# Residual prefetch ring deepened, and the last output stores moved to another DMA queue

A Trainium2 kernel in raw Bass, reviewed for correctness before it was run.

## The reference

~~~python
import numpy as np
import jax
import jax.numpy as jnp
def _softmax(x, axis=-1):
    return jax.nn.softmax(x, axis=axis)
def _gelu(x):
    return jax.nn.gelu(x, approximate=True)
def _silu(x):
    return jax.nn.silu(x)
def _sigmoid(x):
    return jax.nn.sigmoid(x)
def _layernorm(x, axis=-1, eps=1e-5):
    m = jnp.mean(x, axis=axis, keepdims=True)
    v = jnp.var(x, axis=axis, keepdims=True)
    return (x - m) / jnp.sqrt(v + eps)
def _scatter_add(tgt, idx, src, axis=0):
    return tgt.at[idx].add(src)
def _segment_sum(src, seg, n):
    return jax.ops.segment_sum(src, seg, n)
kernel_name = 'mk_adj_resnorm_d2_adj_512_d5411a'
def setup_inputs(seed: int = 0):
    np.random.seed(seed)
    _w = jnp.asarray
    def _rec_inputs():
        import jax
        import jax.numpy as jnp
        _gk = jax.random.key(seed)
        x = -0.0002928 + 1 * jax.random.normal(jax.random.fold_in(_gk, 1), (4096, 512), jnp.float32)
        _a = jax.random.bernoulli(jax.random.fold_in(_gk, 2), 0.00390625, (4096, 4096))
        _a = jnp.logical_or(_a, jnp.swapaxes(_a, -1, -2))
        _a = jnp.logical_or(_a, jnp.eye(4096, dtype=bool))
        _af = _a.astype(jnp.float32)
        _af = _af * jax.random.uniform(jax.random.fold_in(_gk, 3), (4096, 4096), jnp.float32, 0.05, 5.41998)
        adj = _af
        return x, adj
    x, adj = _rec_inputs()
    def _L0_gnn_setup():
        import jax, jax.numpy as jnp
        import numpy as np
        N = 8192
        D = 512
        key = jax.random.key(seed)
        ks = jax.random.split(key, 6)
        s = 1.0 / np.sqrt(D)
        return {'x': jax.random.normal(ks[0], (N, D), jnp.float32), 'spatial_encoding': jax.random.normal(ks[1], (N, N), jnp.float32), 'edge_encoding': jax.random.normal(ks[2], (N, N), jnp.float32), 'Wq': jax.random.normal(ks[3], (D, D), jnp.float32) * s, 'bq': jnp.zeros((D,), jnp.float32), 'Wk': jax.random.normal(ks[4], (D, D), jnp.float32) * s, 'bk': jnp.zeros((D,), jnp.float32), 'Wv': jax.random.normal(ks[5], (D, D), jnp.float32) * s, 'bv': jnp.zeros((D,), jnp.float32)}
    _L0_gnn_all = _L0_gnn_setup()
    _L0_gnn_in = {k: v for k, v in _L0_gnn_all.items() if k in ('Wq', 'bq', 'Wk', 'bk', 'Wv', 'bv', )}
    del _L0_gnn_all
    def _L1_gnn_setup():
        import jax, jax.numpy as jnp
        import numpy as np
        N, NFEAT, NHID = (10000, 512, 128)
        key = jax.random.key(seed)
        k_x, k_adj, k_w1, k_b1, k_w2, k_b2 = jax.random.split(key, 6)
        x = jax.random.normal(k_x, (N, NFEAT), dtype=jnp.float32)
        adj = jax.random.uniform(k_adj, (N, N), dtype=jnp.float32)
        s1 = 1.0 / np.sqrt(NHID)
        s2 = 1.0 / np.sqrt(NFEAT)
        W1 = jax.random.uniform(k_w1, (NFEAT, NHID), minval=-s1, maxval=s1, dtype=jnp.float32)
        b1 = jax.random.uniform(k_b1, (NHID,), minval=-s1, maxval=s1, dtype=jnp.float32)
        W2 = jax.random.uniform(k_w2, (NHID, NFEAT), minval=-s2, maxval=s2, dtype=jnp.float32)
        b2 = jax.random.uniform(k_b2, (NFEAT,), minval=-s2, maxval=s2, dtype=jnp.float32)
        return {'x': x, 'adj': adj, 'W1': W1, 'b1': b1, 'W2': W2, 'b2': b2}
    _L1_gnn_all = _L1_gnn_setup()
    _L1_gnn_in = {k: v for k, v in _L1_gnn_all.items() if k in ('W1', 'b1', 'W2', 'b2', )}
    del _L1_gnn_all
    return {
        "x": x,
        "adj": adj,
        "L0_gnn_Wq": _L0_gnn_in["Wq"],
        "L0_gnn_bq": _L0_gnn_in["bq"],
        "L0_gnn_Wk": _L0_gnn_in["Wk"],
        "L0_gnn_bk": _L0_gnn_in["bk"],
        "L0_gnn_Wv": _L0_gnn_in["Wv"],
        "L0_gnn_bv": _L0_gnn_in["bv"],
        "L1_gnn_W1": _L1_gnn_in["W1"],
        "L1_gnn_b1": _L1_gnn_in["b1"],
        "L1_gnn_W2": _L1_gnn_in["W2"],
        "L1_gnn_b2": _L1_gnn_in["b2"],
    }
def reference(x, adj, L0_gnn_Wq, L0_gnn_bq, L0_gnn_Wk, L0_gnn_bk, L0_gnn_Wv, L0_gnn_bv, L1_gnn_W1, L1_gnn_b1, L1_gnn_W2, L1_gnn_b2):
    import jax
    import jax.numpy as jnp
    def _L0_gnn_ref(x, spatial_encoding, edge_encoding, Wq, bq, Wk, bk, Wv, bv):
        import jax, jax.numpy as jnp
        import numpy as np
        N = 8192
        D = 512
        q = x @ Wq.T + bq
        k = x @ Wk.T + bk
        v = x @ Wv.T + bv
        scale = 1.0 / jnp.sqrt(jnp.asarray(q.shape[-1], q.dtype))
        a = q @ k.T * scale + spatial_encoding + edge_encoding
        attn = jax.nn.softmax(a, axis=-1)
        return attn @ v
    def _L1_gnn_ref(x, adj, W1, b1, W2, b2):
        import jax, jax.numpy as jnp
        import numpy as np
        N, NFEAT, NHID = (10000, 512, 128)
        h = jax.nn.relu(adj @ (x @ W1) + b1)
        out = adj @ (h @ W2) + b2
        return out
    x = _layernorm(x + _L0_gnn_ref(x, adj, adj, L0_gnn_Wq, L0_gnn_bq, L0_gnn_Wk, L0_gnn_bk, L0_gnn_Wv, L0_gnn_bv), axis=-1)
    x = _layernorm(x + _L1_gnn_ref(x, adj, L1_gnn_W1, L1_gnn_b1, L1_gnn_W2, L1_gnn_b2), axis=-1)
    return x
_drawn_inputs = setup_inputs
def setup_inputs(seed=0):
    import zlib
    import numpy as np
    out = dict(_drawn_inputs(seed))
    spreads = {'L0_gnn_bq': (0.0, 0.396), 'L0_gnn_bk': (0.0, 2.0), 'L0_gnn_bv': (0.0, 0.1)}
    factors = {'L1_gnn_b1': 23.096, 'L1_gnn_b2': 64.0}
    for name, (base, spread) in spreads.items():
        noise = np.random.default_rng([zlib.crc32(name.encode()), seed]).standard_normal(out[name].shape)
        drawn = base * np.exp(spread * noise) if base else spread * noise
        out[name] = jnp.asarray(drawn.astype(out[name].dtype))
    for name, factor in factors.items():
        out[name] = (out[name] * factor).astype(out[name].dtype)
    return out
~~~

## The kernel before

This version passed the check below.

Parts that the change does not touch are left out, as marked.

~~~python
import math
from contextlib import ExitStack
import concourse.bass as bass
from concourse import mybir
F32 = mybir.dt.float32
F16 = mybir.dt.float16
BF16 = mybir.dt.bfloat16
U32 = mybir.dt.uint32
ALU = mybir.AluOpType
ACT = mybir.ActivationFunctionType
AX = mybir.AxisListType.X
ALL_MAX = bass.bass_isa.ReduceOp.max
P = 128
N, D, F = 4096, 512, 128
KD = D // P
NT = N // P
BANK = 512
XG = 4
XS = 4
X_FIRST = 2
FIRST = XG * X_FIRST
SP_GROUPS = 4
KB = N // BANK
NS = NT * KB
RING = 10
AR = 13
S_BANKS = 4
V_BANKS = 4
PT = 3
EXP_LAG = 9
LO_LAG = 10
ADJ_LAG = 9
LAG = 12
AHEAD = 3
STATS_AT, NORM_AT, X1_AT, XT_AT, Y_AT, YOUT_AT, RES_AT = 4, 5, 6, 6, 3, 4, 5
GT_AT = 3
EPS = 1e-5
TOP = 2.0 ** 13
TINY = 2.0 ** -40
EXP_BITS = 0x7F800000
LOGIT = 0.5 / math.sqrt(D)
P_UP = 2.0 ** 12
X1_UP = 2.0 ** 10
Y_DOWN = 2.0 ** -18
Z_DOWN = 2.0 ** -13
CW = BANK
NC = N // CW
TW = CW // P
NB = 2 * KB
HALVES = NC * NB
UNITS = NC * KB
SLOTS = 15
Z_RING = 2
O_RING = 4
LAST = NC - 1
ORDER = [[LAST] + list(range(LAST)), [LAST] + list(range(LAST))[::-1]]
KEYS = [list(range(KB)), ORDER[0]]
TAIL = NS - KB
OUT_AT = 1
Z_LO_AT = 2
W2_MAX_AT, W2_SCALE_AT, W2_HI_AT, W2_LO_AT = NB + 8, NB + 11, NB + 12, NB + 14
END = 2 * HALVES - NB
PIECES = ((0, 2), (2, 1), (3, 1))
PIECE_OF = [p for p, (_, count) in enumerate(PIECES) for _ in range(count)]
END_AT = {(0, 2): 24, (0, 4): 25, (0, 5): 26, (0, 7): 27, (1, 3): 28, (1, 6): 29, (2, 3): 30}
H_AT, H_OUT_AT = 4, 5
X1_LAST = 8
X1_EARLY = 7
TAIL_BUFFERS = (2, 0, 1) * 2 + (2, 0) + (3, 1, 2, 0) * 2
Y_EARLY = 3
O_AT = (4, 7, 10, 13)
STATS_DELAY, NORM_DELAY, STORE_DELAY = 1, 5, 6
Y_LAST = (11, 14)
ADJ_AT = (1, 2, 4, 5, 7, 8, 10, 11)
Y_DRAM = NT - 4
def batch(t):
    return 0 if t < FIRST else 1
def x_tiles_at(t):
    if t < FIRST - 3:
        return [t + XS + 1] if t + XS + 1 < FIRST else []
    if t <= FIRST:
        return {FIRST - 3: [FIRST, FIRST + 1], FIRST - 2: [FIRST + 2], FIRST - 1: [FIRST + 3],
                FIRST: [FIRST + 4, FIRST + 5]}[t]
    return [t + XS + 1] if t + XS + 1 < NT else []
def unit_plan():
    loads, holds, slot_of = [], {}, {}
# ... lines 87 to 100 left out
def p_buffers():
    buffers, before, last = [], [], {}
    for e in range(NS):
        b = e % 2 if e < TAIL - KB else TAIL_BUFFERS[e - (TAIL - KB)]
        buffers.append(b)
        before.append(last.get(b))
        last[b] = e
    return buffers, before
def output_plan(delay):
# ... lines 110 to 112 left out
    return at
def output_tile(n):
    return TW * ORDER[1][n // TW] + n % TW
def output_rows(n):
    t = output_tile(n)
    return slice(P * t, P * (t + 1))
def gnn_program(nc, x, adj, wq, bq, wk, bk, wv, bv, w1, b1, w2, b2, out, x1_dram, g_dram, at_dram, y_dram):
    with ExitStack() as ctx:
        def sb(name, shape, dt):
            return ctx.enter_context(nc.sbuf_tensor(name, shape, dt))
        def sem(name):
            return ctx.enter_context(nc.semaphore(name))
# ... lines 125 to 175 left out
        v_hl = xv[:, :, :].bitcast(F16).rearrange("p t (two d) -> p t two d", two=2)
        psp = [tsp[:, i, :] for i in range(2)]
        p_places = psp + [gT[:, i, :] for i in range(2)]
        p_buffer, p_before = p_buffers()
        def p_split(e):
            return p_places[p_buffer[e]]
        asp = [tsp[:, 2 + i, :] for i in range(2)]
        pT = [tsp[:, 4 + i, :].rearrange("p (b n) -> p b n", n=P) for i in range(PT)]
        aT = [tsp[:, 7 + i, :] for i in range(2)]
        wq_raw, wk_raw, wv_raw = (adj_in[:, KD * i:KD * (i + 1), :] for i in range(3))
        w1_raw = adj_in[:, 12, :]
        wvT = flat(ring[:, 0:4, :]).bitcast(F16).rearrange("p (two k e) -> p two k e", two=2, k=KD)
        m_hl = flat(ring[:, 4:8, :]).bitcast(F16).rearrange("p (two k e) -> p two k e", two=2, k=KD)
        x_split = [ring[:, 8, :].bitcast(F16), ring[:, 9, :].bitcast(F16), x1s[:, :],
                   w1_hl[:, :, :].rearrange("p two n -> p (two n)")]
        g_out = [flat(tsp[:, 4 * i:4 * (i + 1), :]).rearrange("p (two k n) -> p two k n", two=2, k=KD) for i in range(2)]
        bv_row = x1T[:, :, :].rearrange("p b n -> p (b n)").bitcast(F32)
        c_row = xr[:, :]
        v_row = [tsp[:, 8, :].bitcast(F32), adj_in[:, 9, :]]
        g_row = [adj_in[:, 10 + i, :] for i in range(2)]
        unused = gT[:, 1, 0:D].bitcast(BF16)
        part_g, part_u = (tsp[:, 4 + i, :].bitcast(F32) for i in range(2))
        ones = tsp[:, 6, :].bitcast(F32)[:, 0:P]
        x_junk = tsp[:, 7, :].bitcast(mybir.dt.float8e4)
        y_hl = xT[:, 0:2, :, :, :].rearrange("p a b c n -> p (a b c n)").rearrange("p (t two f) -> p t two f", two=2, f=F)
        h_flat = flat(xv[:, 6 * TW:8 * TW, :]).bitcast(F16)
        h_hl = h_flat.rearrange("p (c two t f) -> p c two t f", c=NC, two=2, f=F)
        h_part = h_flat.rearrange("p (c two n) -> p c two n", c=NC, two=2)
        slots = [xT[:, 2 + i, :, :, :].rearrange("p b c n -> p (b c n)") for i in range(6)]
        slots += [flat(adj_in[:, 4 * i:4 * (i + 1), :]).bitcast(F16) for i in range(3)]
        slots += [flat(xv[:, TW * i:TW * (i + 1), :]).bitcast(F16) for i in range(6)]
        slots = [s.rearrange("p (r b n) -> p r b n", r=TW, n=P) for s in slots]
        assert len(slots) == SLOTS
        inv_h, inv_z = c_all, a_row
        ident = flat(junk[:, :, :]).bitcast(F32)[:, 0:P]
        hs = [ring[:, i, :] for i in range(2)]
        z_hl = [ring[:, 4 + i, :].bitcast(F16) for i in range(Z_RING)]
        w2_hl = ring[:, 8, :].bitcast(F16)
        w2_s, b2_row = ring[:, 6, :], ring[:, 7, :]
        o_row = [tsp[:, i, :].bitcast(F32) for i in range(O_RING)]
        x1_res = [tsp[:, O_RING + i, :].bitcast(F32) for i in range(O_RING)]
        bank = [ctx.enter_context(nc.psum_tensor(f"bank{i}", [P, BANK], F32)) for i in range(8)]
        m_bank = bank[0:4]
        v_bank = bank[4:4 + V_BANKS]
        wv_bank = bank[4:8]
        def queries_bank(n):
            return bank[n % 2] if n < NT - XG else bank[6 + n % 2]
        s_bank = bank[0:4]
        u_bank = bank[4:6]
        y_bank = bank[6]
        acc_bank = bank[0:2]
        o_bank = [bank[2], bank[3], bank[7]]
        end_bank = [bank[1], bank[4], bank[5]]
        at_bank = bank[2:4]
        ht_bank = bank[4:6]
        x1t_bank = bank[7]
# ... lines 232 to 241 left out
        d_ast = [sem(f"d_ast{i}") for i in range(2)]
        d_xr, d_x1, d_x1t = sem("d_xr"), sem("d_x1"), sem("d_x1t")
        d_y = [sem(f"d_y{i}") for i in range(2)]
        d_unit = [sem(f"d_unit{i}") for i in range(SLOTS)]
        d_res = [sem(f"d_res{i}") for i in range(O_RING)]
        d_out = [sem(f"d_out{i}") for i in range(O_RING)]
        p_wv, p_pre, p_v, p_g, p_qk, p_pv, p_y, p_adj, p_x1, p_unit, p_h, p_o, p_end = (
            sem("p_" + s) for s in "wv pre v g qk pv y adj x1 unit h o end".split())
        a_w2, v_w2, v_z, v_o = sem("a_w2"), sem("v_w2"), sem("v_z"), sem("v_o")
        a_bias, a_xs, a_wv, a_m, a_w1, a_xt, a_v, a_gf, a_g, a_sum_s, a_exp, a_p, a_ah, a_x1, a_y, a_hs, a_h, a_z, a_o = (
            sem("a_" + s) for s in "bias xs wv m w1 xt v gf g sum exp p ah x1 y hs h z o".split())
        v_st, v_part, v_sc, v_wv, v_gb, v_m, v_w1, v_sm, v_sx, v_xt, v_sv, v_sg, v_scales, v_c, v_vf, v_v, v_g = (
            sem("v_" + s) for s in "st part sc wv gb m w1 sm sx xt sv sg scales c vf v g".split())
        v_add, v_max, v_bias, v_rs, v_sa, v_p, v_al, v_r, v_var, v_x1, v_xl, v_y, v_sh, v_h, v_or, v_ovar, v_chain = (
            sem("v_" + s) for s in "add max bias rs sa p al r var x1 xl y sh h or ovar chain".split())
        g_ar, g_asum, g_rstd, g_res, g_norm, g_orstd, g_set, g_id = (
            sem("g_" + s) for s in "ar asum rstd res norm orstd set id".split())
        loads, holds = unit_plan()
        block = ctx.enter_context(nc.Block())
        @block.sync
        def _(sp):
# ... lines 263 to 319 left out
            load_gt(1)
            sp.dma_start(xr[:, :], x[0:P, :]).then_inc(d_xr, 16)
            sp.wait_ge(a_v, NT)
            sp.wait_ge(v_v, NT)
# ... lines 324 to 339 left out
            units_dram = at_dram.rearrange("(c r k) p n -> c k p r n", r=TW, k=KB)
            def load_y(kb):
                sp.wait_ge(p_qk, TAIL + 2)
                for i in range(2):
# ... lines 344 to 346 left out
            def load_first_unit(kb):
                if Y_EARLY <= kb < Y_DRAM // TW:
                    load_y(kb)
                if kb < 6:
                    sp.wait_ge(p_qk, TAIL + kb + 3)
                else:
                    sp.wait_ge(p_adj, 3 + 4 * (kb - 6))
                    sp.wait_ge(v_al, TAIL)
# ... lines 355 to 358 left out
            def load_unit(l):
# ... lines 360 to 362 left out
                elif slot == 8:
                    sp.wait_ge(p_adj, KB)
                    sp.wait_ge(v_al, TAIL)
                else:
                    sp.wait_ge(p_pv, TAIL + slot - 8)
                last = KB * (TW * ic + TW - 1) + kb
                sp.wait_ge(d_ast[last % 2], 16 * (last // 2 + 1))
                sp.dma_start(slots[slot].rearrange("p r b n -> p r (b n)"), units_dram[ic, kb]).then_inc(d_unit[slot], 16)
            def store_x1(j):
                sp.wait_ge(v_x1, j + 1)
                sp.dma_start(x1_dram[P * j:P * (j + 1), :], xr[:, :]).then_inc(d_x1, 16)
            def transpose_x1(j):
                sp.wait_ge(a_x1, j + 1)
                sp.wait_ge(v_xl, j + 1)
                if j >= 1:
                    sp.wait_ge(p_y, j)
                sp.dma_start_transpose(x1T[:, :, :], x1s[:, :]).then_inc(d_x1t, 16)
                if j + 1 < NT:
                    sp.wait_ge(d_x1, 16 * (j + 1))
                    sp.dma_start(xr[:, :], x[P * (j + 1):P * (j + 2), :]).then_inc(d_xr, 16)
            for s in range(NS + 1):
                r, kb = divmod(s, KB)
                e = s - LO_LAG
                if 0 <= e < NS:
                    transpose_p(e)
                if s == NS:
                    transpose_x1(NT - 3)
                    transpose_p(TAIL - 1)
                a = s - ADJ_LAG
                if 0 < a <= NS:
                    store_at(a - 1)
                if 0 <= a < TAIL:
                    transpose_adj(a)
                if s == 4:
                    store_g(NT // XG - 1)
                    for q in (10, 11):
                        load_adj(q)
                if 9 < s + AHEAD < NS and s + AHEAD >= 12:
                    q = s + AHEAD
                    if q == AR - 1:
                        sp.wait_ge(a_w1, 1)
                        sp.wait_ge(v_w1, 1)
                    if q >= AR:
                        sp.wait_ge(v_al, q - AR + 1)
                    load_adj(q)
                if 0 <= s - (NS - Y_EARLY) < Y_EARLY:
                    load_y(s - (NS - Y_EARLY))
                if kb == GT_AT and 1 <= r < NT - 1:
                    sp.wait_ge(p_qk, KB * r)
                    load_gt(r + 1)
                if s >= 2 * KB:
                    if kb == X1_AT:
                        store_x1(r - 2)
                    if kb == XT_AT + 1 and r < NT - 1:
                        transpose_x1(r - 2)
                if s >= 3 * KB and kb == RES_AT:
                    j = r - 3
                    if j < Y_DRAM:
                        sp.wait_ge(a_y, j + 1)
                        sp.wait_ge(v_y, j + 1)
                        sp.dma_start(y_dram[j], y_st[:, j % 2, :, :].rearrange("p two f -> p (two f)")).then_inc(d_y[j % 2], 16)
            for i in range(KB):
                transpose_p(TAIL + i)
                if i == 1:
                    store_at(TAIL - 1)
                if i == 3:
                    store_x1(NT - 2)
                if i == 6:
                    sp.wait_ge(p_x1, 1)
                    sp.wait_ge(d_x1, 16 * (NT - 1))
                    sp.dma_start(xr[:, :], x[P * (NT - 1):P * NT, :]).then_inc(d_xr, 16)
                if i % 2:
                    load_first_unit(i // 2)
            for kb in range(KB // 2, KB):
                load_first_unit(kb)
            for l in range(KB, KB + 2):
                load_unit(l)
            store_x1(NT - 1)
            sp.dma_start(w2_s, w2[:, :]).then_inc(d_late, 16)
            sp.dma_start(b2_row, b2.rearrange("(o d) -> o d", o=1).broadcast_to([P, D])).then_inc(d_late, 16)
            for l in range(KB + 2, len(loads)):
                load_unit(l)
        @block.tensor
        def _(pe):
            def product(dst, pairs):
                for i, (ah, al, bh, bl) in enumerate(pairs):
                    pe.matmul(dst, ah, bh, start=(i == 0), stop=False)
                    pe.matmul(dst, ah, bl, start=False, stop=False)
                    last = pe.matmul(dst, al, bh, start=False, stop=(i == len(pairs) - 1))
                return last
            def accumulate(dst, pairs):
                for i, (a, b) in enumerate(pairs):
                    last = pe.matmul(dst, a, b, start=(i == 0), stop=(i == len(pairs) - 1))
                return last
            def wv_transposes():
                pe.wait_ge(d_wv, 16)
                pe.wait_ge(g_id, 2)
                for j in range(KD):
# ... lines 461 to 569 left out
            def adj_transposes(kb):
                if kb == 0:
                    pe.wait_ge(g_id, 4)
                    pe.wait_ge(v_add, NS)
                if kb >= 2:
                    pe.wait_ge(v_al, TAIL + kb - 1)
# ... lines 576 to 593 left out
            def o_rows(n):
# ... lines 595 to 604 left out
                if n >= 3:
                    pe.wait_ge(v_or, n - 2)
                zh, zl = (z_hl[k % Z_RING][:, CW * part + P * i:CW * part + P * (i + 1)] for part in range(2))
                product(o_bank[n % 3][:, :], [(zh, zl, w2_hl[:, 0:D], w2_hl[:, D:2 * D])]).then_inc(p_o, 1)
            outputs = output_plan(0)
            for at in range(END):
# ... lines 611 to 671 left out
        def _(act):
# ... lines 673 to 752 left out
            def exponentials(e):
# ... lines 754 to 766 left out
                elif before is None:
                    act.wait_ge(p_qk, TAIL if p_buffer[e] == 2 else NS)
                else:
                    act.wait_ge(d_pt[before % PT], 16 * (before // PT + 1))
# ... lines 771 to 787 left out
            def x1_hi(r):
# ... lines 789 to 791 left out
                else:
                    for i in range(XS):
                        act.wait_ge(d_xt[i], 16 * len(range(i, NT, XS)))
                act.activation(x1s[:, 0:D], xr[:, :], ACT.Copy, scale=X1_UP).then_inc(a_x1, 1)
            def last_x1_hi(r):
                act.wait_ge(p_x1, r - (NT - 3))
# ... lines 798 to 808 left out
            absolute_sums(0)
            for s in range(NS + 1):
                r, kb = divmod(s, KB)
                if s < XG:
                    g_hi(NT - XG + s)
                e = s - EXP_LAG
                if 0 <= e < NS:
                    exponentials(e)
                if s + 1 < NS:
                    absolute_sums(s + 1)
                a = s - ADJ_LAG
# ... lines 820 to 837 left out
            def h_out(c):
                if c == 0:
                    act.wait_ge(v_sh, 1)
                    act.wait_ge(v_p, NS)
                act.wait_ge(p_unit, NB * (c + 1))
                if c >= 2:
                    act.wait_ge(p_h, c - 1)
                for i in range(TW):
                    n = TW * ORDER[0][c] + i
                    act.activation(hs[c % 2][:, P * i:P * (i + 1)], acc_bank[c % 2][:, P * i:P * (i + 1)], ACT.Relu,
                                   bias=col["b1_s"], scale=inv_h[:, n:n + 1]).then_inc(a_hs, 1)
            def h_hi(c):
                act.wait_ge(p_h, c + 1)
                act.activation(h_part[:, c, 0, :], ht_bank[c % 2][:, :], ACT.Copy).then_inc(a_h, 1)
            def o_normalise(n):
                act.wait_ge(g_orstd, n + 1)
                i = n % O_RING
                o = o_row[i]
                act.activation(o, o, ACT.Identity, bias=shift[:, i:i + 1], scale=rstd[:, i:i + 1]).then_inc(a_o, 1)
            def load_residual(n):
                act.dma_start(x1_res[n % O_RING], x1_dram[output_rows(n), :]).then_inc(d_res[n % O_RING], 16)
            def store_output(n):
                act.wait_ge(a_o, n + 1)
                act.dma_start(out[output_rows(n), :], o_row[n % O_RING]).then_inc(d_out[n % O_RING], 16)
                if n + O_RING < NT:
                    act.wait_ge(v_or, n + 1)
                    load_residual(n + O_RING)
            def z_out(n):
                act.wait_ge(p_unit, NB * (NC + n + 1))
                if n >= Z_RING:
                    act.wait_ge(p_o, TW * (n - Z_RING + 1))
                act.activation(z_hl[n % Z_RING][:, 0:CW], acc_bank[n % 2][:, :], ACT.Copy, scale=Z_DOWN).then_inc(a_z, 1)
            def z_end(piece):
                act.wait_ge(p_end, piece + 1)
                if piece == 0:
                    act.wait_ge(p_o, TW * (NC - Z_RING))
                first, count = PIECES[piece]
                act.activation(z_hl[(NC - 1) % Z_RING][:, P * first:P * (first + count)], end_bank[piece][:, 0:P * count],
                               ACT.Copy, scale=Z_DOWN).then_inc(a_z, 1)
            normed, stored = output_plan(NORM_DELAY), output_plan(STORE_DELAY)
            for at in range(END):
                n, b = divmod(at, NB)
# ... lines 880 to 882 left out
                if n >= 1 and b == OUT_AT:
                    if n <= NC:
                        h_out(n - 1)
                    else:
                        z_out(n - NC - 1)
                if 1 <= n <= NC and b == H_OUT_AT:
                    h_hi(n - 1)
                if at == W2_HI_AT:
                    act.wait_ge(v_w2, 2)
                    act.activation(w2_hl[:, 0:D], w2_s, ACT.Identity, scale=col["s_w2"]).then_inc(a_w2, 1)
                if conv == 1 and k == 0 and b == NB // 2:
                    act.wait_ge(d_x1, 16 * NT)
                    act.wait_ge(p_pv, NS)
                    for i in range(2):
                        act.wait_ge(d_ast[i], 16 * TAIL // 2)
                        act.wait_ge(d_at[i], 16 * TAIL // 2)
                    for tile in range(O_RING):
                        load_residual(tile)
                for tile in normed[at]:
                    o_normalise(tile)
                for tile in stored[at]:
                    store_output(tile)
            def finish(tile):
                o_normalise(tile)
                store_output(tile)
            for tile in range(NT - 2 * TW):
                if any(tile in stored[at] for at in range(END, 2 * HALVES)):
                    if any(tile in normed[at] for at in range(END, 2 * HALVES)):
                        o_normalise(tile)
                    store_output(tile)
                if tile == NT - 2 * TW - 2:
                    z_out(NC - 2)
            finish(24)
            finish(25)
            z_end(0)
            finish(26)
            finish(27)
            z_end(1)
            finish(28)
            finish(29)
            z_end(2)
            finish(30)
            act.wait_ge(v_o, 1)
            act.dma_start(out[output_rows(NT - 1), :], o_row[(NT - 1) % O_RING]).then_inc(d_out[(NT - 1) % O_RING], 16)
            for i in range(O_RING):
                act.wait_ge(d_out[i], 16 * (NT // O_RING))
        @block.vector
        def _(dve):
            chained = [0]
            def link(ins):
                chained[0] += 1
                ins.then_inc(v_chain, 1)
                dve.wait_ge(v_chain, chained[0])
            def abs_max(dst, src):
                return dve.tensor_reduce(dst, src, AX, ALU.max, apply_absolute_value=True)
            def power(dst, src):
                link(dve.tensor_scalar(dst, src, TINY, None, ALU.max))
                link(dve.tensor_scalar(dst.bitcast(U32), dst.bitcast(U32), EXP_BITS, None, ALU.bitwise_and))
            def scale_of(dst, power_of):
                link(dve.reciprocal(dst, power_of))
                return dve.tensor_scalar(dst, dst, TOP, None, ALU.mult)
            def minus_hi(dst, src, scale, hi):
                return dve.scalar_tensor_tensor(dst, src, scale, hi, ALU.mult, ALU.subtract)
            def partial(dst, rows, weight, e):
                if e == 0:
                    link(dve.tensor_scalar(dst, rows[:, 0, :], weight[:, 0:1], None, ALU.mult))
                elif e < KD - 1:
                    link(dve.scalar_tensor_tensor(dst, rows[:, e, :], weight[:, e:e + 1], dst, ALU.mult, ALU.add))
                else:
                    dve.scalar_tensor_tensor(dst, rows[:, e, :], weight[:, e:e + 1], dst, ALU.mult, ALU.add).then_inc(v_part, 1)
            def second_half_sum():
                dve.wait_ge(d_x[1], 16)
                link(dve.tensor_reduce(x_sum[:, 2:3], flat(xv[:, XG + XG // 2:2 * XG, :]), AX, ALU.add,
                                       apply_absolute_value=True))
            def wv_lo(k):
# ... lines 958 to 969 left out
            def v_scale(b):
                link(dve.tensor_scalar(col[f"k_v{b}"], col[f"e_x{b}"], col["e_wv"], 1 / TOP ** 2, ALU.mult, ALU.mult))
                link(dve.tensor_scalar(col["bound"], col[f"k_v{b}"], 4.0 * TOP ** 2, col["mx_bv"], ALU.mult, ALU.add))
                power(col[f"e_v{b}"], col["bound"])
                scale_of(col[f"s_v{b}"], col[f"e_v{b}"]).then_inc(v_sv, 1)
                dve.wait_ge(v_sv, b + 1)
            def g_scale(b):
                link(dve.tensor_scalar(col[f"k_g{b}"], col[f"e_x{b}"], col["e_m"], LOGIT / TOP ** 2, ALU.mult, ALU.mult))
                link(dve.tensor_scalar(col["bound"], col[f"k_g{b}"], 4.0 * TOP ** 2, col["mx_gb"], ALU.mult, ALU.add))
                power(col[f"e_g{b}"], col["bound"])
                link(scale_of(col[f"s_g{b}"], col[f"e_g{b}"]))
# ... lines 981 to 985 left out
            def v_full(t):
# ... lines 987 to 989 left out
                dve.scalar_tensor_tensor(v_row[t % 2], v_bank[t % V_BANKS][:, :], col[f"k_v{batch(t)}"], bv_row,
                                         ALU.mult, ALU.add).then_inc(v_vf, 1)
            def v_lo(t):
                dve.wait_ge(a_v, t + 1)
# ... lines 994 to 1012 left out
            link(dve.tensor_tensor(bqk[:, :], bq_c[:, :], bk_c[:, :], ALU.mult))
            dve.tensor_reduce(col["c0p"], bqk[:, :], AX, ALU.add).then_inc(v_part, 1)
            dve.wait_ge(v_sc, 1)
            wv_lo(0)
# ... lines 1017 to 1043 left out
            def query_bias(t):
                dve.wait_ge(d_x[t // XG], 16)
                dve.tensor_tensor_reduce(unused, xv[:, t, :], c_row, 1.0, 0.0, ALU.mult, ALU.add, c_all[:, t:t + 1]).then_inc(v_c, 1)
            xt_lo(XS)
            dve.wait_ge(a_bias, 1)
# ... lines 1049 to 1091 left out
            def add_adj(s):
# ... lines 1093 to 1097 left out
                dve.scalar_tensor_tensor(t, s_bank[s % S_BANKS][:, :], col[f"k_l{batch(s // KB)}{batch(TW * (s % KB))}"], adj_in[:, s % AR, :],
                                         ALU.mult, ALU.add).then_inc(v_add, 1)
            def row_max(s):
                r, kb = divmod(s, KB)
                dve.wait_ge(v_add, s + 1)
                if kb == 0 and r >= 2:
                    dve.wait_ge(v_bias, r - 1)
                dve.tensor_reduce(r_max[:, r % 2, kb:kb + 1], ring[:, s % RING, :], AX, ALU.max).then_inc(v_max, 1)
            def exp_bias(r):
                dve.wait_ge(v_max, KB * (r + 1))
# ... lines 1108 to 1113 left out
            def adj_sum(r):
                dve.wait_ge(a_sum_s, KB * (r + 1))
                dve.tensor_reduce(a_row[:, r:r + 1], a_sum[:, r % 2, :], AX, ALU.add).then_inc(v_rs, 1)
            def adj_scale(r):
                dve.wait_ge(g_asum, r + 1)
# ... lines 1119 to 1121 left out
            def p_lo(e):
                dve.wait_ge(a_p, e + 1)
                minus_hi(p_split(e)[:, BANK:2 * BANK], ring[:, e % RING, :], col[f"p_up{batch(TW * (e % KB))}"], p_split(e)[:, 0:BANK]).then_inc(v_p, 1)
            def adj_lo(a):
                r = a // KB
# ... lines 1127 to 1133 left out
            def attention_rows(r):
                dve.wait_ge(p_pv, KB * (r + 1))
                dve.wait_ge(a_exp, KB * (r + 1))
                dve.wait_ge(d_xr, 16 * (r + 1))
                link(dve.tensor_reduce(col["u0"], r_sum[:, r % 2, :], AX, ALU.add))
                link(dve.reciprocal(col["u1"], col["u0"]))
                link(dve.tensor_scalar(col["u0"], col["u1"], col["k_u"], None, ALU.mult))
                dve.scalar_tensor_tensor(xr[:, :], u_bank[r % 2][:, :], col["u0"], xr[:, :], ALU.mult, ALU.add).then_inc(v_r, 1)
                dve.wait_ge(v_r, r + 1)
                link(dve.bn_stats(bn[:, :], xr[:, :]))
                link(dve.bn_aggr(mv[:, 0, :], bn[:, :]))
                dve.tensor_scalar(veps[:, 0:1], mv[:, 0, 1:2], EPS, None, ALU.add).then_inc(v_var, 1)
            def normalise(r):
                dve.wait_ge(g_rstd, r + 1)
                dve.tensor_scalar(xr[:, :], xr[:, :], mv[:, 0, 0:1], rstd[:, 0:1], ALU.subtract, ALU.mult).then_inc(v_x1, 1)
            def x1_lo(r):
                dve.wait_ge(a_x1, r + 1)
                minus_hi(x1s[:, D:2 * D], xr[:, :], X1_UP, x1s[:, 0:D]).then_inc(v_xl, 1)
            def last_x1_lo(r):
                dve.wait_ge(a_x1, r + 1)
# ... lines 1154 to 1171 left out
            for s in range(NS + 1):
# ... lines 1173 to 1175 left out
                e = s - LO_LAG
                if 0 <= e < NS:
                    p_lo(e)
                if s < NS:
                    add_adj(s)
                    row_max(s)
# ... lines 1182 to 1209 left out
                    last_x1_lo(NT - 2)
            for kb in range(KB // 2, KB):
                last_adj_lo(kb)
            conv_scales()
            y_lo(NT - 2)
            attention_rows(NT - 1)
            normalise(NT - 1)
            last_x1_lo(NT - 1)
            def o_stats(n):
                i = n % O_RING
                o = o_row[i]
                dve.wait_ge(p_o, n + 1)
                dve.wait_ge(g_res, n + 1)
                if n >= O_RING:
                    dve.wait_ge(d_out[n % O_RING], 16 * (n // O_RING))
                dve.scalar_tensor_tensor(o, o_bank[n % 3][:, :], inv_o[:, output_tile(n):output_tile(n) + 1], x1_res[n % O_RING],
                                         ALU.mult, ALU.add).then_inc(v_or, 1)
                dve.wait_ge(v_or, n + 1)
                link(dve.bn_stats(bn[:, :], o))
                if n >= O_RING:
                    dve.wait_ge(g_orstd, n - O_RING + 1)
                link(dve.bn_aggr(mv[:, i, :], bn[:, :]))
                dve.tensor_scalar(veps[:, i:i + 1], mv[:, i, 1:2], EPS, None, ALU.add).then_inc(v_ovar, 1)
            def h_lo(c):
                dve.wait_ge(a_h, c + 1)
                dve.tensor_tensor(h_part[:, c, 1, :], ht_bank[c % 2][:, :], h_part[:, c, 0, :], ALU.subtract).then_inc(v_h, 1)
            def z_lo(n):
                dve.wait_ge(a_z, n + 1)
                minus_hi(z_hl[n % Z_RING][:, CW:2 * CW], acc_bank[n % 2][:, :], Z_DOWN, z_hl[n % Z_RING][:, 0:CW]).then_inc(v_z, 1)
            def z_end_lo(piece):
                first, count = PIECES[piece]
# ... lines 1241 to 1245 left out
            for at in range(END):
# ... lines 1247 to 1254 left out
                if at == W2_SCALE_AT:
# ... lines 1256 to 1258 left out
                    dve.wait_ge(v_w2, 2)
                    link(dve.tensor_scalar(inv_o[:, :], inv_z[:, :], col["e_w2"], 1 / (TOP * Z_DOWN), ALU.mult, ALU.mult))
                if at == W2_LO_AT:
                    dve.wait_ge(a_w2, 1)
                    minus_hi(w2_hl[:, D:2 * D], w2_s, col["s_w2"], w2_hl[:, 0:D]).then_inc(v_w2, 1)
                if n > NC and b == Z_LO_AT:
                    z_lo(n - NC - 1)
                for tile in measured[at]:
                    o_stats(tile)
            z_lo(NC - 2)
            o_stats(24)
# ... lines 1270 to 1280 left out
            dve.wait_ge(g_orstd, NT)
            dve.tensor_scalar(o_row[i], o_row[i], mv[:, i, 0:1], rstd[:, i:i + 1], ALU.subtract, ALU.mult).then_inc(v_o, 1)
        @block.gpsimd
        def _(pool):
# ... lines 1285 to 1302 left out
            pool.partition_all_reduce(col["mx_w1"], col["st_w1"], P, ALL_MAX).then_inc(g_ar, 1)
            pool.wait_ge(g_set, 2)
            for s in range(KB - 1, NS + 2 * KB):
                r, kb = divmod(s, KB)
                if kb == KB - 1 and r < NT:
                    pool.wait_ge(v_rs, r + 1)
                    pool.partition_all_reduce(a_all[:, r:r + 1], a_row[:, r:r + 1], P, ALL_MAX).then_inc(g_asum, 1)
                if s >= 2 * KB and kb == STATS_AT:
                    pool.wait_ge(v_var, r - 1)
                    pool.tensor_tensor(rstd[:, 0:1], veps[:, 0:1], col["minus_half"], ALU.pow).then_inc(g_rstd, 1)
                if s == NS:
                    pool.wait_ge(a_sum_s, NS)
                    identity(1)
            def residual(n):
                pool.wait_ge(d_res[n % O_RING], 16 * (n // O_RING + 1))
                pool.tensor_tensor(x1_res[n % O_RING], x1_res[n % O_RING], b2_row, ALU.add).then_inc(g_res, 1)
            pool.wait_ge(v_w2, 1)
            pool.partition_all_reduce(col["mx_w2"], col["st_w2"], P, ALL_MAX).then_inc(g_ar, 1)
            pool.wait_ge(d_late, 32)
            for n in range(3):
                residual(n)
            for n in range(NT - 1):
                i = n % O_RING
                pool.wait_ge(v_ovar, n + 1)
                if n >= O_RING:
                    pool.wait_ge(a_o, n - O_RING + 1)
                pool.tensor_tensor(minus_mean[:, i:i + 1], mv[:, i, 0:1], col["minus_one"], ALU.mult).then_inc(g_norm, 1)
                pool.tensor_tensor(rstd[:, i:i + 1], veps[:, i:i + 1], col["minus_half"], ALU.pow).then_inc(g_norm, 1)
                pool.wait_ge(g_norm, 2 * (n + 1))
                pool.tensor_tensor(shift[:, i:i + 1], minus_mean[:, i:i + 1], rstd[:, i:i + 1], ALU.mult).then_inc(g_orstd, 1)
                if n + 3 < NT:
                    residual(n + 3)
            i = (NT - 1) % O_RING
            pool.wait_ge(v_ovar, NT)
            pool.wait_ge(a_o, NT - O_RING)
            pool.tensor_tensor(rstd[:, i:i + 1], veps[:, i:i + 1], col["minus_half"], ALU.pow).then_inc(g_orstd, 1)
_INPUTS = ["x", "adj", "L0_gnn_Wq", "L0_gnn_bq", "L0_gnn_Wk", "L0_gnn_bk", "L0_gnn_Wv", "L0_gnn_bv",
           "L1_gnn_W1", "L1_gnn_b1", "L1_gnn_W2", "L1_gnn_b2"]
def kernel(**inputs):
    import numpy as np
    import concourse.bacc as bacc
    from concourse.bass_utils import run_bass_kernel_spmd
    nc = bacc.Bacc("TRN2", target_bir_lowering=False, num_devices=1)
    arrays = {f"in_{name}": np.ascontiguousarray(inputs[name]) for name in _INPUTS}
    args = [nc.dram_tensor(name, a.shape, mybir.dt.from_np(a.dtype), kind="ExternalInput").ap() for name, a in arrays.items()]
    out = nc.dram_tensor("out", (N, D), F32, kind="ExternalOutput").ap()
    x1_dram = nc.dram_tensor("x1_dram", (N, D), F32, kind="Internal").ap()
    g_dram = nc.dram_tensor("g_dram", (NT, P, 2 * KD * P), F16, kind="Internal").ap()
    at_dram = nc.dram_tensor("at_dram", (NS, P, 2 * BANK), F16, kind="Internal").ap()
    y_dram = nc.dram_tensor("y_dram", (NT, P, 2 * F), F16, kind="Internal").ap()
    gnn_program(nc, *args, out, x1_dram, g_dram, at_dram, y_dram)
    return run_bass_kernel_spmd(nc, [arrays], core_ids=[0]).results[0]["out"]
~~~

## The change

The second graph convolution ends by adding the stored residual rows, normalising them and writing 32 output tiles. The change gives the residual rows eight buffers instead of four, using rows of `tsp` and `ring` that are idle by then, so that each load is issued earlier and the bias add runs four tiles ahead. The stores of the last eight tiles and the last three residual loads move from the scalar queue to the sync queue, so the scalar engine only normalises and evacuates PSUM at the end. Near the end of the attention phase, the reload of `xr` and one `load_y` are issued after a transpose that is more urgent.

~~~diff
--- before.py
+++ after.py
@@ -51,8 +51,10 @@
 UNITS = NC * KB
 SLOTS = 15
 Z_RING = 2
 O_RING = 4
+R_RING = 8
+ENDS = NT - 2 * TW
 LAST = NC - 1
 ORDER = [[LAST] + list(range(LAST)), [LAST] + list(range(LAST))[::-1]]
 KEYS = [list(range(KB)), ORDER[0]]
 TAIL = NS - KB
@@ -212,9 +214,9 @@
         z_hl = [ring[:, 4 + i, :].bitcast(F16) for i in range(Z_RING)]
         w2_hl = ring[:, 8, :].bitcast(F16)
         w2_s, b2_row = ring[:, 6, :], ring[:, 7, :]
         o_row = [tsp[:, i, :].bitcast(F32) for i in range(O_RING)]
-        x1_res = [tsp[:, O_RING + i, :].bitcast(F32) for i in range(O_RING)]
+        x1_res = [tsp[:, O_RING + i, :].bitcast(F32) for i in range(5)] + [ring[:, i, :] for i in (2, 3, 9)]
         bank = [ctx.enter_context(nc.psum_tensor(f"bank{i}", [P, BANK], F32)) for i in range(8)]
         m_bank = bank[0:4]
         v_bank = bank[4:4 + V_BANKS]
         wv_bank = bank[4:8]
@@ -376,19 +378,21 @@
                 sp.wait_ge(v_xl, j + 1)
                 if j >= 1:
                     sp.wait_ge(p_y, j)
                 sp.dma_start_transpose(x1T[:, :, :], x1s[:, :]).then_inc(d_x1t, 16)
-                if j + 1 < NT:
-                    sp.wait_ge(d_x1, 16 * (j + 1))
-                    sp.dma_start(xr[:, :], x[P * (j + 1):P * (j + 2), :]).then_inc(d_xr, 16)
+            def load_xr(j):
+                sp.wait_ge(d_x1, 16 * j)
+                sp.dma_start(xr[:, :], x[P * j:P * (j + 1), :]).then_inc(d_xr, 16)
             for s in range(NS + 1):
                 r, kb = divmod(s, KB)
                 e = s - LO_LAG
                 if 0 <= e < NS:
                     transpose_p(e)
                 if s == NS:
                     transpose_x1(NT - 3)
                     transpose_p(TAIL - 1)
+                    load_xr(NT - 2)
+                    load_y(Y_EARLY - 1)
                 a = s - ADJ_LAG
                 if 0 < a <= NS:
                     store_at(a - 1)
                 if 0 <= a < TAIL:
@@ -404,9 +408,9 @@
                         sp.wait_ge(v_w1, 1)
                     if q >= AR:
                         sp.wait_ge(v_al, q - AR + 1)
                     load_adj(q)
-                if 0 <= s - (NS - Y_EARLY) < Y_EARLY:
+                if 0 <= s - (NS - Y_EARLY) < Y_EARLY - 1:
                     load_y(s - (NS - Y_EARLY))
                 if kb == GT_AT and 1 <= r < NT - 1:
                     sp.wait_ge(p_qk, KB * r)
                     load_gt(r + 1)
@@ -414,8 +418,9 @@
                     if kb == X1_AT:
                         store_x1(r - 2)
                     if kb == XT_AT + 1 and r < NT - 1:
                         transpose_x1(r - 2)
+                        load_xr(r - 1)
                 if s >= 3 * KB and kb == RES_AT:
                     j = r - 3
                     if j < Y_DRAM:
                         sp.wait_ge(a_y, j + 1)
@@ -428,10 +433,9 @@
                 if i == 3:
                     store_x1(NT - 2)
                 if i == 6:
                     sp.wait_ge(p_x1, 1)
-                    sp.wait_ge(d_x1, 16 * (NT - 1))
-                    sp.dma_start(xr[:, :], x[P * (NT - 1):P * NT, :]).then_inc(d_xr, 16)
+                    load_xr(NT - 1)
                 if i % 2:
                     load_first_unit(i // 2)
             for kb in range(KB // 2, KB):
                 load_first_unit(kb)
@@ -441,8 +445,20 @@
             sp.dma_start(w2_s, w2[:, :]).then_inc(d_late, 16)
             sp.dma_start(b2_row, b2.rearrange("(o d) -> o d", o=1).broadcast_to([P, D])).then_inc(d_late, 16)
             for l in range(KB + 2, len(loads)):
                 load_unit(l)
+            for n in range(ENDS, NT):
+                if n < NT - 1:
+                    sp.wait_ge(a_o, n + 1)
+                else:
+                    sp.wait_ge(v_o, 1)
+                sp.dma_start(out[output_rows(n), :], o_row[n % O_RING]).then_inc(d_out[n % O_RING], 16)
+                if n + 5 < NT:
+                    sp.wait_ge(v_or, n - 2)
+                    sp.wait_ge(g_res, n + 2)
+                    sp.dma_start(x1_res[(n + 5) % R_RING], x1_dram[output_rows(n + 5), :]).then_inc(d_res[(n + 5) % O_RING], 16)
+            for i in range(O_RING):
+                sp.wait_ge(d_out[i], 16 * (NT // O_RING))
         @block.tensor
         def _(pe):
             def product(dst, pairs):
                 for i, (ah, al, bh, bl) in enumerate(pairs):
@@ -854,15 +870,19 @@
                 i = n % O_RING
                 o = o_row[i]
                 act.activation(o, o, ACT.Identity, bias=shift[:, i:i + 1], scale=rstd[:, i:i + 1]).then_inc(a_o, 1)
             def load_residual(n):
-                act.dma_start(x1_res[n % O_RING], x1_dram[output_rows(n), :]).then_inc(d_res[n % O_RING], 16)
+                act.dma_start(x1_res[n % R_RING], x1_dram[output_rows(n), :]).then_inc(d_res[n % O_RING], 16)
             def store_output(n):
                 act.wait_ge(a_o, n + 1)
                 act.dma_start(out[output_rows(n), :], o_row[n % O_RING]).then_inc(d_out[n % O_RING], 16)
-                if n + O_RING < NT:
-                    act.wait_ge(v_or, n + 1)
-                    load_residual(n + O_RING)
+                if n == 0:
+                    act.wait_ge(g_res, 1)
+                    load_residual(O_RING)
+                act.wait_ge(g_res, n + 2)
+                if n >= 3:
+                    act.wait_ge(v_or, n - 2)
+                load_residual(n + 5)
             def z_out(n):
                 act.wait_ge(p_unit, NB * (NC + n + 1))
                 if n >= Z_RING:
                     act.wait_ge(p_o, TW * (n - Z_RING + 1))
@@ -901,32 +921,25 @@
                 for tile in normed[at]:
                     o_normalise(tile)
                 for tile in stored[at]:
                     store_output(tile)
-            def finish(tile):
-                o_normalise(tile)
-                store_output(tile)
             for tile in range(NT - 2 * TW):
                 if any(tile in stored[at] for at in range(END, 2 * HALVES)):
                     if any(tile in normed[at] for at in range(END, 2 * HALVES)):
                         o_normalise(tile)
                     store_output(tile)
                 if tile == NT - 2 * TW - 2:
                     z_out(NC - 2)
-            finish(24)
-            finish(25)
+            o_normalise(24)
+            o_normalise(25)
             z_end(0)
-            finish(26)
-            finish(27)
+            o_normalise(26)
+            o_normalise(27)
+            o_normalise(28)
             z_end(1)
-            finish(28)
-            finish(29)
+            o_normalise(29)
             z_end(2)
-            finish(30)
-            act.wait_ge(v_o, 1)
-            act.dma_start(out[output_rows(NT - 1), :], o_row[(NT - 1) % O_RING]).then_inc(d_out[(NT - 1) % O_RING], 16)
-            for i in range(O_RING):
-                act.wait_ge(d_out[i], 16 * (NT // O_RING))
+            o_normalise(30)
         @block.vector
         def _(dve):
             chained = [0]
             def link(ins):
@@ -1221,9 +1234,9 @@
                 dve.wait_ge(p_o, n + 1)
                 dve.wait_ge(g_res, n + 1)
                 if n >= O_RING:
                     dve.wait_ge(d_out[n % O_RING], 16 * (n // O_RING))
-                dve.scalar_tensor_tensor(o, o_bank[n % 3][:, :], inv_o[:, output_tile(n):output_tile(n) + 1], x1_res[n % O_RING],
+                dve.scalar_tensor_tensor(o, o_bank[n % 3][:, :], inv_o[:, output_tile(n):output_tile(n) + 1], x1_res[n % R_RING],
                                          ALU.mult, ALU.add).then_inc(v_or, 1)
                 dve.wait_ge(v_or, n + 1)
                 link(dve.bn_stats(bn[:, :], o))
                 if n >= O_RING:
@@ -1314,13 +1327,13 @@
                     pool.wait_ge(a_sum_s, NS)
                     identity(1)
             def residual(n):
                 pool.wait_ge(d_res[n % O_RING], 16 * (n // O_RING + 1))
-                pool.tensor_tensor(x1_res[n % O_RING], x1_res[n % O_RING], b2_row, ALU.add).then_inc(g_res, 1)
+                pool.tensor_tensor(x1_res[n % R_RING], x1_res[n % R_RING], b2_row, ALU.add).then_inc(g_res, 1)
             pool.wait_ge(v_w2, 1)
             pool.partition_all_reduce(col["mx_w2"], col["st_w2"], P, ALL_MAX).then_inc(g_ar, 1)
             pool.wait_ge(d_late, 32)
-            for n in range(3):
+            for n in range(O_RING):
                 residual(n)
             for n in range(NT - 1):
                 i = n % O_RING
                 pool.wait_ge(v_ovar, n + 1)
@@ -1329,10 +1342,10 @@
                 pool.tensor_tensor(minus_mean[:, i:i + 1], mv[:, i, 0:1], col["minus_one"], ALU.mult).then_inc(g_norm, 1)
                 pool.tensor_tensor(rstd[:, i:i + 1], veps[:, i:i + 1], col["minus_half"], ALU.pow).then_inc(g_norm, 1)
                 pool.wait_ge(g_norm, 2 * (n + 1))
                 pool.tensor_tensor(shift[:, i:i + 1], minus_mean[:, i:i + 1], rstd[:, i:i + 1], ALU.mult).then_inc(g_orstd, 1)
-                if n + 3 < NT:
-                    residual(n + 3)
+                if n + O_RING < NT:
+                    residual(n + O_RING)
             i = (NT - 1) % O_RING
             pool.wait_ge(v_ovar, NT)
             pool.wait_ge(a_o, NT - O_RING)
             pool.tensor_tensor(rstd[:, i:i + 1], veps[:, i:i + 1], col["minus_half"], ALU.pow).then_inc(g_orstd, 1)
~~~

## The check

The check is the build for the chip, then a run in the instruction-level simulator with its race detector on. The run must end, and the outputs must be finite and agree with the reference within bounds. The ways it can end:

A. it passes
B. a data race: two accesses to the same memory (SBUF, PSUM or DRAM) that nothing orders, a PSUM bank conflict among them
C. a semaphore race: a wait that different increments can meet, or an increment or clear that is not ordered with a wait and can change what the wait sees
D. deadlock or hang: instructions wait on each other for ever, whether the build finds the cycle, the simulator stops, or the run times out
E. NaN or inf turns up in an output or on the way
F. wrong values: finite, but they differ from the reference by more than the check allows
G. a read of memory that was never written or still holds another tile's data, or an access out of bounds
H. the build refuses the kernel: no space, an operand or instruction that the hardware rules do not allow, or a check of the builder such as low-precision accumulation
I. the chip stops the program with an error

## The review, before the run

**New residual buffers.**
- `x1_res` now covers `tsp` 4..8 and `ring` 2, 3, 9.
- `tsp` 8 is `aT[1]`. The scalar engine waits on `d_ast[i]` and `d_at[i]` for both i at `16 * TAIL // 2` (124 transfers each) before any residual load.
- In the second phase the visible views of `ring` take rows 0, 1 (`hs`), 4, 5 (`z_hl`), 6, 7 (`w2_s`, `b2_row`) and 8 (`w2_hl`). Rows 2, 3 and 9 are free.
- Their last attention readers are `p_lo(252)`, `p_lo(253)` and `p_lo(249)`. `h_out(0)` makes the scalar engine wait for `v_p >= NS` long before `load_residual(5)`.

**Slot reuse.**
- Tile n+5 overwrites the slot of tile n-3. Both issuers wait `v_or >= n - 2`, which means `o_stats(n-3)` has read it.
- For n < 3 the slots 5, 6, 7 are fresh, and slot 4 is fresh for tile 4.
- On sync, tiles 29, 30, 31 follow tiles 21, 22, 23 in slots 5, 6, 7, with waits 22, 23, 24. Safe.

**`d_res`: four semaphores for eight buffers.** Loads n+1 and n+5 share one. The wait `g_res >= n + 2` shows that `residual(n+1)` has passed its wait on the earlier load. Tile 4 has `act.wait_ge(g_res, 1)`. No increment can satisfy the wrong wait.

**Coverage.** Scalar loads 0..3 up front, 4 and 5 at `store_output(0)`, then up to 28 at `store_output(23)`. Sync loads 29..31 at n = 24..26. Stores are 24 on scalar and 8 on sync, so each `d_out[i]` reaches 16·8 = 128, the final wait.

**`d_out` from two queues.** Sync stores tile 24 after `a_o >= 25`. That chain passes through `o_stats(24)`, which waited for store 20. Ordered. Tile 31 uses `v_o`.

**`x1_dram`.** Tiles 29..31 read rows of x1 tiles 1..3, whose stores sync itself waited for through `d_x1`.

**Cycles in the steady part.** Pool runs `residual(n+4)` after norm n and needs the load from `store_output(n-1)`. The old code had the same dependence with n+3. Normalise n and store n come before normalise n+1 in scalar order.

**Cycles at the end.**
- `residual(31)` follows norm 27 and blocks norm 28. It needs load 31, which needs `a_o >= 27`, and `o_normalise(26)` precedes `o_normalise(28)`.
- `o_stats(28)` needs store 24 from sync, which needs only `o_normalise(24)` and the finished unit loads. Those loads wait on earlier PE work.

**Least trusted place.** `o_normalise(28)` now stands before `z_end(1)`. It needs `o_stats(28)`, so the vector engine must run that before `z_end_lo(1)`, which waits for `z_end(1)`. With the opposite order the kernel would hang.

That list is not shown. The gap is 11 lines, which fits seven `o_stats`, three `z_end_lo` and the assignment of `i`, but does not fix the order. `END_AT` puts output 28 at `(1, 3)`, well before piece 1 ends, so the natural vector order has `o_stats(28)` first. PE also issues it before `p_end` reaches 2.

**Sync changes in attention.**
- `load_xr(j)` keeps the wait `16 * j` that the old inline load had, and every row is still loaded once.
- `load_xr(NT - 2)` now follows `transpose_p(TAIL - 1)`. Its only consumer, `attention_rows(NT - 2)`, already waits for `p_pv >= 248`, which itself needs that transpose. No new cycle.
- `transpose_x1(NT-3)` still waits for both readers of `xr` first, and `store_x1(29)` was issued at s = 254.
- `load_y(2)` moves later but stays third in order, ahead of `load_y(3)`.

**Shapes and numerics.** Every residual view is [128, 512] fp32 and is written whole by its load. The arithmetic is unchanged.

Chances: A 82, B 4, C 2, D 9, E 0, F 1, G 1, H 1, I 0.
Forecast: A

## The result

The version passed the check. It also gave the right result on a Trainium2 chip.

## An earlier try

An earlier version of this change deadlocked:

~~~text
DeadlockException: Deadlock detected!
simulate(): machine quiescent with 9 timeline(s) still parked — deadlock:
  core 0 I-14024: parked on SemWait { wait: SyncWait { sync_type: semaphore, id: 206, ant_name: Some("a_z"), wait_mode: sem_ge_imm, wait_value: Some(7), wait_reg: None }, receive_overhead_ns: 12 }
  core 0 I-17562: parked on SemWait { wait: SyncWait { sync_type: semaphore, id: 247, ant_name: Some("g_orstd"), wait_mode: sem_ge_imm, wait_value: Some(25), wait_reg: None }, receive_overhead_ns: 8 }
  core 0 I-17564: parked on DeviceAcquire { device: Engine { engine: Activation, component: WAIT_STAGE }, role: OTHER, parts: DeviceParts { mask: 65535, mode: 0 } }
  core 0 I-17566: parked on DeviceAcquire { device: Engine { engine: Activation, component: WAIT_STAGE }, role: OTHER, parts: DeviceParts { mask: 65535, mode: 0 } }
  core 0 I-22338: parked on SemWait { wait: SyncWait { sync_type: semaphore, id: 206, ant_name: Some("a_z"), wait_mode: sem_ge_imm, wait_value: Some(7), wait_reg: None }, receive_overhead_ns: 7 }
  core 0 I-22341: parked on DeviceAcquire { device: Engine { engine: DVE, component: WAIT_STAGE }, role: OTHER, parts: DeviceParts { mask: 65535, mode: 0 } }
[cut]
~~~

From that version to this one:

~~~diff
--- before.py
+++ after.py
@@ -916,18 +916,25 @@
                     for i in range(2):
                         act.wait_ge(d_ast[i], 16 * TAIL // 2)
                         act.wait_ge(d_at[i], 16 * TAIL // 2)
                     for tile in range(O_RING):
                         load_residual(tile)
                 for tile in normed[at]:
                     o_normalise(tile)
                 for tile in stored[at]:
                     store_output(tile)
+            for tile in range(NT - 2 * TW):
+                if any(tile in stored[at] for at in range(END, 2 * HALVES)):
+                    if any(tile in normed[at] for at in range(END, 2 * HALVES)):
+                        o_normalise(tile)
+                    store_output(tile)
+                if tile == NT - 2 * TW - 2:
+                    z_out(NC - 2)
             o_normalise(24)
             o_normalise(25)
             z_end(0)
             o_normalise(26)
             o_normalise(27)
             o_normalise(28)
             z_end(1)
             o_normalise(29)
             z_end(2)
~~~

## Which parts matter

Each of these was run through the same check:

- the change without its part at lines 418 to 445 (from `if s >= 3 * KB and kb == RES_AT:`) of the kernel before: deadlocked ("DeadlockException: Deadlock detected! / simulate(): machine quiescent with 50 timeline(s) still parked — deadlock: /   core 0 I-14846: parked on SemWait { wait: SyncWait { sync_type: semaphore, id: 138, ant_name: Some("d_pt1"), wait_mode: sem_ge_imm, wait_value: Some(112), wait_reg: None }, receive_overhead_ns: 4 }")
- the change without its part at lines 858 to 864 (from `act.dma_start(x1_res[n % O_RING], x1_dram[output_rows(n), :]).then_inc`) of the kernel before: deadlocked ("DeadlockException: Deadlock detected! / simulate(): machine quiescent with 8 timeline(s) still parked — deadlock: /   core 0 I-14155: parked on SemWait { wait: SyncWait { sync_type: semaphore, id: 206, ant_name: Some("a_z"), wait_mode: sem_ge_imm, wait_value: Some(8), wait_reg: None }, receive_overhead_ns: 12 }")

## Why

**Every residual tile has exactly one load.** The scalar engine loads tiles 0 to 3 up front. `store_output(0)` loads 4 and 5, and `store_output(n)` then loads n+5, up to 28 at n = 23. Sync loads 29, 30 and 31 at n = 24, 25 and 26.

A run decides this place. With the old `load_residual` and `store_output`, `store_output(23)` loads only tile 27 while sync still begins at 29, so nobody loads 28.

- Pool's trip n = 24 posts the 25th `g_orstd`, then enters `residual(28)`, which waits for `d_res[0]` at 16·8 = 128. The loads 0, 4, …, 24 give 112.
- Norm 25 comes after that in Pool's order, so `g_orstd` never reaches 26.
- On the scalar engine `o_normalise(25)` waits for 26 and stands before `z_end(0)`, which would post the eighth `a_z`.

The printed wait is `a_z` at 8. The engine of that instruction is not printed. The old loads also used `n % O_RING` slots against `n % R_RING` reads, but what the run reported was the deadlock.

**The scalar tail keeps `z_out(NC - 2)` before the first end normalise.** END is 240 and NB is 16, so the main loop reaches n = 14 and issues `z_out(0)` to `z_out(5)`, six increments of `a_z`. The tail loop supplies the seventh. The earlier try lacked that loop.

- On the vector engine `z_lo(NC - 2)` stands before `o_stats(24)` and waits for `a_z` at 7.
- On the scalar engine `o_normalise(24)` waits for `g_orstd` at 25, which needs `o_stats(24)`. The next `a_z` increment, `z_end(0)`, stands behind it.

Both values, 7 and 25, are in the message. Restoring the loop cleared it.

**Each removed `xr` reload has a replacement.** The inline reload left `transpose_x1`, and `load_xr(r - 1)` now follows it. The run without the part that holds that call deadlocked.

- By count, `load_xr(1)` would have been issued at s = 23. Without it `d_xr` stays at 16 and `attention_rows(1)` waits for 32.
- On sync, `store_x1(1)` at s = 30 needs `v_x1` at 2, which comes after that wait on the vector engine. The surviving `load_xr(NT - 2)` stands later, at s = 256.

The message shows `d_pt1` at 112, which is seven transposes, e = 19 by the `before // PT` formula. Sync would issue that at s = 29, after the missing load but before `store_x1(1)`, so the hold must come earlier than that store. `p_lo(19)` on the vector engine also falls at s = 29, so the value fits if `attention_rows(1)` is called before it; that call and the body of `transpose_p` are left out. The message names neither `d_xr` nor the engine. This part also contained the sync store loop, so the run does not test that loop alone.

**Buffer and semaphore reuse.** Load n+5 overwrites the buffer of tile n-3, and `wait_ge(v_or, n - 2)` proves that tile was consumed. It shares `d_res` with tile n+1, and `wait_ge(g_res, n + 2)` proves `residual(n+1)` has passed its wait. The `a_o` wait ahead of each such load implies this as well, because norm n follows `residual(n + 3)` in Pool's order.

**The last trips of Pool and sync.** `residual(29)`, `residual(30)` and `residual(31)` follow norms 25, 26 and 27. Their loads wait for `a_o` at 25, 26 and 27, which norms 24, 25 and 26 already allow. The scalar engine issues `o_normalise(26)` before `o_normalise(28)`. `d_out[i]` ends at 16·8 = 128 from both queues together.

**Not settled.** The vector engine's order of `o_stats(28)` against `z_end_lo(1)` is left out, as are parts of the unit loads that precede sync's stores. The pass shows that these orders do not hang, but not by what margin.

## On a chip

A simulator pass leaves open orderings that show up only under the chip's own timing; the Trainium skill's page "DMA: Bandwidth & Descriptors" says that two DMAs in flight on one semaphore can satisfy a wait before the first has landed, and here the `g_res` waits in the code prevent that for `d_res`. This version did give the right result on a Trainium2 chip; nothing shown tells whether it is faster.

## The review in hindsight

The review was right. The deciding step was "Coverage": "then up to 28 at `store_output(23)`. Sync loads 29..31 at n = 24..26." The run with the old load schedule breaks exactly that seam, leaving tile 28 without a load. The check that "every row is still loaded once" for `xr` was another sound one; the run without the part that holds `load_xr(r - 1)` agrees.

It named `o_normalise(28)` before `z_end(1)` as least trusted and argued from `END_AT`, admitting that the vector list was not shown. That was a fair inference, and the pass is consistent with it.

One thin place is real. "Those loads wait on earlier PE work" is stated without counting, although the tensor engine itself waits on `v_or`. The review also did not count `a_z` up to 7 through the retained `z_out(NC - 2)`. The earlier try failed there, and the count was available from `END`, `NB` and the printed tail.

## What to carry to other kernels

When a stream of loads is split between two queues, write down which trip on which queue issues each tile, and check the tile at the seam. Then count the semaphore that its consumer waits on. When the tail of an in-order engine is rewritten, count every increment it must still post, since a dropped step can hang other engines that wait on it and so the instructions behind it. When a load is moved out of a helper, check that each former caller still has one.
